# A change to a kernel

A Trainium2 kernel in raw Bass. Each change is traced through the code before it is run; then its result is given, and at the end why.

## The inputs

From the reference program:

~~~python
kernel_name = 'mk_adj_ffn_d1_adj_256_57b0e8'
~~~

The reference program's inputs, by name, type and shape:

~~~text
x: float32 [128, 128, 256]
adj: float32 [128, 128, 128]
L0_gnn_W: float32 [256, 256]
L0_gnn_a: float32 [512, 1]
L0_ffn_Wr: float32 [256, 8]
L0_ffn_br: float32 [8]
L0_ffn_W1: float32 [8, 256, 256]
L0_ffn_b1: float32 [8, 256]
L0_ffn_g1: float32 [8, 256]
L0_ffn_be1: float32 [8, 256]
L0_ffn_m1: float32 [8, 256]
L0_ffn_v1: float32 [8, 256]
L0_ffn_W2: float32 [8, 256, 256]
L0_ffn_b2: float32 [8, 256]
L0_ffn_g2: float32 [8, 256]
L0_ffn_be2: float32 [8, 256]
L0_ffn_m2: float32 [8, 256]
L0_ffn_v2: float32 [8, 256]
L0_ffn_Wo: float32 [8, 256, 256]
L0_ffn_bo: float32 [8, 256]
~~~

## The kernel

This version passes the check below. Parts that the changes do not touch are left out, as marked.

~~~python
from contextlib import ExitStack
import concourse.bass as bass
from concourse import mybir
F32 = mybir.dt.float32
F32R = mybir.dt.float32r
ALU = mybir.AluOpType
ACT = mybir.ActivationFunctionType
AX_X = mybir.AxisListType.X
P = 128
LN_EPS = 1e-5
ADJ_EPS = 1e-6
BN_EPS = 1e-3
# ... lines 13 to 17 left out
def adj_ffn(nc, x, adj, gnn_w, gnn_a, wr, br, w1, b1, g1, be1, m1, v1, w2, b2, g2, be2, m2, v2, wo, bo, out):
    B, N, D = x.shape
    E = wr.shape[1]
    C = D // P
    GB = 4
    T = GB * N
    G = B // GB
    HB = GB // 2
    EC = E * C
    H = T // 2
    Q = 7
# ... lines 29 to 31 left out
    out_g = out.rearrange("(g b) n d -> g n b d", b=GB)
    x1_dram = nc.dram_tensor("x1_scratch", (G, P, GB * D), F32, kind="Internal").ap()
    with ExitStack() as ctx:
        def sb(name, shape, dt=F32, stack=ctx):
            return stack.enter_context(nc.sbuf_tensor(name, shape, dt))
        def sem(name, stack=ctx):
            return stack.enter_context(nc.semaphore(name))
# ... lines 39 to 45 stand in the diff
        w_lo = sb("w_lo", [P, E, C, D], F32R)
# ... lines 47 to 54 stand in the diff
        wr_sb = sb("wr_sb", [P, C, E])
        br_sb = sb("br_sb", [P, E])
        bo_sb = sb("bo_sb", [E, D])
        w_bc = sb("w_bc", [P, E, P])
        h2 = sb("h2", [P, C, T])
        resb = sb("resb", [P, GB, D])
        x1 = [h2[:, :, :].rearrange("p c (t n) -> p (c t) n", n=D),
              w_bc[:, :, :].rearrange("p (b t) n -> p b (t n)", b=GB)]
        acc = resb
        x1t = sb("x1t", [P, GB, D])
        xs = sb("xs", [P, Q + 1, H])
        xq_hi = sb("xq_hi", [P, Q, H], F32R)
        xq_lo = sb("xq_lo", [P, Q, H], F32R)
        ps_wide = ctx.enter_context(nc.psum_tensor("ps_wide", [P, 2 * C, T], F32))
        ps_l1 = ps_wide[:, 0:C, :]
        ps_l2 = ps_wide[:, C:2 * C, :]
# ... lines 71 to 77 stand in the diff
        xT_ready = sem("xT_ready")
        xs_copied = sem("xs_copied")
# ... lines 80 to 84 left out
        def load_x1(sp, t):
            wait(sp, xT_ready, t)
            sp.dma_start(x1t[:, :, :].rearrange("p b d -> p (b d)"), x1_dram[t]).then_inc(x1_loaded, 16)
        def tile_normalise(dve, t, graphs):
            dve.wait_ge(x1_loaded, 16 * (t + 1))
            for b4 in graphs:
                last = nc.vector.tensor_scalar(x1t[:, b4, :], x1t[:, b4, :], mean_all[:, t, b4:b4 + 1],
                                               rstd_all[:, t, b4:b4 + 1], ALU.subtract, ALU.mult)
            last.then_inc(xn_ready, 1)
# ... lines 94 to 107 left out
        def tile_sums(pool, t):
            pool.wait_ge(xs_copied, t + 1)
            nc.gpsimd.tensor_tensor(xs[:, T1, :], xs[:, B12, :], xs[:, B11, :], ALU.subtract).then_inc(xs_sum, 1)
            nc.gpsimd.tensor_tensor(xs[:, T3, :], xs[:, B22, :], xs[:, B12, :], ALU.subtract).then_inc(xs_sum, 1)
            pool.wait_ge(xs_sum, 4 * t + 2)
            nc.gpsimd.tensor_tensor(xs[:, T2, :], xs[:, B22, :], xs[:, T1, :], ALU.subtract).then_inc(xs_sum, 1)
            pool.wait_ge(xs_sum, 4 * t + 3)
            nc.gpsimd.tensor_tensor(xs[:, T4, :], xs[:, B21, :], xs[:, T2, :], ALU.subtract).then_inc(xs_sum, 1)
        def tile_high(act, t, group):
            act.wait_ge(xs_sum, 4 * (t + 1))
            q = slice(*X_GROUPS[group])
            nc.scalar.activation(xq_hi[:, q, :], xs[:, q, :], ACT.Copy).then_inc(xqhi_done, 1)
        def tile_low(dve, t, group):
            dve.wait_ge(xqhi_done, 3 * t + group + 1)
            q = slice(*X_GROUPS[group])
            nc.vector.tensor_tensor(xq_lo[:, q, :], xs[:, q, :], xq_hi[:, q, :].bitcast(F32),
                                    ALU.subtract).then_inc(xqlo_done, 1)
# ... lines 125 to 131 left out
        def add_group(g):
            p = g % 2
            for b4 in range(GB):
                last = nc.vector.scalar_tensor_tensor(out=acc[:, b4, :], in0=x1[p][:, b4, :],
                                                      scalar=rstd_all[:, g, b4:b4 + 1], in1=acc[:, b4, :],
                                                      op0=ALU.mult, op1=ALU.add)
            last.then_inc(acc_done, 1)
        with ExitStack() as sa:
            def sba(name, shape, dt=F32):
                return sb(name, shape, dt, sa)
            def ps(name, shape):
                return sa.enter_context(nc.psum_tensor(name, shape, F32))
# ... lines 144 to 153 stand in the diff
            st = [sba(f"st_{i}", [P, 2 * GB, 6]) for i in range(2)]
            sum1 = sba("sum1", [P, 2 * GB])
            dif1 = sba("dif1", [P, 2 * GB])
            var1 = sba("var1", [P, 2 * GB])
            sqr1 = sba("sqr1", [P, 2 * GB])
            ve1 = sba("ve1", [P, 2 * GB])
            two_means = sba("two_means", [P, GB])
            mean_w = sba("mean_w", [P, P])
            xnT = sba("xnT", [P, C, T])
            wh = [sba(f"wh{i}", [P, GB, D + 2]) for i in range(2)]
            neg_m = sba("neg_m", [P, GB])
# ... lines 165 to 176 left out
            ps_s = ps("ps_s", [P, GB, N])
# ... lines 178 to 182 left out
            wq_done = sem("wq_done", sa)
            w_hi_done = sem("w_hi_done", sa)
            w_done = sem("w_done", sa)
# ... lines 186 to 195 stand in the diff
            res_loaded = [sem(f"res_loaded{i}", sa) for i in range(2)]
            adj_loaded = [sem(f"adj_loaded{i}", sa) for i in range(2)]
# ... lines 198 to 201 left out
            dev_done = sem("dev_done", sa)
            mean_w_set = sem("mean_w_set", sa)
            col_mean_ready = sem("col_mean_ready", sa)
            gw_centred = sem("gw_centred", sa)
# ... lines 206 to 208 left out
            wh_copied = sem("wh_copied", sa)
# ... lines 210 to 215 left out
            p_done = sem("p_done", sa)
# ... lines 217 to 230 left out
            def num(g):
                return 2 * g[0] + g[1]
            def ago(g, n):
                q = g[1] - n
                return (g[0] + q // 2, q % 2)
            def exists(g):
                return not isinstance(g[0], int) or 0 <= num(g) < G
# ... lines 238 to 246 left out
            def is_step(g, n):
                return isinstance(g[0], int) and num(g) == n
# ... lines 249 to 254 left out
            def _(sp):
                def load_x(g):
                    p = g[1]
                    wait(sp, xnT_ready, 2 * (num(g) - 1))
                    wait(sp, bnst1, num(g) - 1)
# ... lines 260 to 266 stand in the diff
                        sp.dma_start(bn_rows[:, layer, i, :],
                                     r.rearrange("e (c p) -> (e c) p", p=P)).then_inc(small_loaded, 16)
                sp.dma_start(wr_sb[:, :, :], wr.rearrange("(c p) e -> p c e", p=P)).then_inc(small_loaded, 16)
                sp.dma_start(br_sb[:, :], br.partition_broadcast(P)).then_inc(small_loaded, 16)
                sp.dma_start(bo_sb[:, :], bo).then_inc(small_loaded, 16)
                def step(g, layer):
                    p = g[1]
                    if layer == 1 and p == 0:
                        e = g[0] - K0
                        sp.wait_ge(wq_done, e + 1)
# ... lines 277 to 279 left out
                    if layer == 2:
                        i = second(g)
                        sp.wait_ge(wq_done, E + 1)
# ... lines 283 to 296 left out
                    if exists(g):
                        wait(sp, p_done, 2 * (num(g) - 1))
# ... lines 299 to 308 left out
                for i in range(2 * K2, G + 3):
                    step((i // 2, i % 2), 0)
            @block.gpsimd
# ... lines 312 to 319 stand in the diff
                nc.gpsimd.affine_select(out=ident[:, :], in_=ident[:, :], compare_op=ALU.not_equal, fill=1.0,
                                        base=0, pattern=[[-1, P]], channel_multiplier=1).then_inc(setup_done, 1)
                pool.wait_ge(setup_done, 1)
                def deviations(k):
                    p = k[1]
                    m = ago(k, 3)
                    cols = slice(0 if exists(k) else GB, 2 * GB if exists(m) else GB)
# ... lines 327 to 331 left out
                    wait(pool, dev_done, num(k))
                    nc.gpsimd.tensor_tensor(dif1[:, cols], st[p][:, cols, 1], st[p][:, cols, 4],
                                            ALU.subtract).then_inc(var1_step, 1)
                    nc.gpsimd.tensor_tensor(sum1[:, cols], st[p][:, cols, 2], st[p][:, cols, 5],
                                            ALU.add).then_inc(var1_step, 1)
                    if with_x1:
                        nc.gpsimd.tensor_tensor(two_means[:, :], st[p][:, GB:, 1], st[p][:, GB:, 4],
                                                ALU.add).then_inc(two_means_done, 1)
                    pool.wait_ge(var1_step, 4 * num(k) + 2)
                    nc.gpsimd.tensor_tensor(sqr1[:, cols], dif1[:, cols], dif1[:, cols], ALU.mult).then_inc(var1_step, 1)
                    nc.gpsimd.tensor_scalar(var1[:, cols], sum1[:, cols], 4.0 / D, 4.0 * LN_EPS, ALU.mult,
                                            ALU.add).then_inc(var1_step, 1)
                    if with_x1:
                        pool.wait_ge(two_means_done, num(m) + 1)
                        nc.gpsimd.tensor_tensor(mean_all[:, num(m), :], two_means[:, :], half_cols[:, :],
                                                ALU.mult).then_inc(mean2_done, 1)
                    pool.wait_ge(var1_step, 4 * num(k) + 4)
                    nc.gpsimd.tensor_tensor(ve1[:, cols], var1[:, cols], sqr1[:, cols], ALU.add).then_inc(ve1_done, 1)
# ... lines 350 to 352 left out
                    nc.gpsimd.tensor_tensor(dev[:, num(k), cols], ve1[:, cols], minus_half[:, cols],
                                            ALU.pow).then_inc(dev_done, 1)
                def batch_norm_constants():
# ... lines 356 to 359 left out
                    nc.gpsimd.tensor_scalar(bn_tmp[:, 0], bn_in[:, :, 4, :], BN_EPS, None, ALU.add).then_inc(bn_step, 1)
                    nc.gpsimd.tensor_tensor(bn_tmp[:, 2], bn_in[:, :, 1, :], bn_in[:, :, 3, :],
                                            ALU.subtract).then_inc(bn_step, 1)
# ... lines 363 to 365 left out
                    nc.gpsimd.tensor_tensor(scale, bn_in[:, :, 0, :], bn_tmp[:, 1], ALU.mult).then_inc(bn_step, 1)
                    pool.wait_ge(bn_step, 5)
                    nc.gpsimd.tensor_tensor(bn_tmp[:, 3], bn_tmp[:, 2], scale, ALU.mult).then_inc(bn_step, 1)
                    pool.wait_ge(bn_step, 6)
# ... lines 370 to 375 stand in the diff
                        pool.wait_ge(w_loaded, 32 * (e + 1))
                        nc.gpsimd.tensor_tensor(ws[:, 1, :], ws[:, Q, :], ws[:, 4, :], ALU.add).then_inc(wq_sum, 1)
                        nc.gpsimd.tensor_tensor(ws[:, 5, :], ws[:, 0, :], ws[:, Q, :],
                                                ALU.subtract).then_inc(wq_sum, 1)
                        pool.wait_ge(wq_sum, 4 * e + 2)
                        nc.gpsimd.tensor_tensor(ws[:, 3, :], ws[:, 1, :], ws[:, 0, :],
                                                ALU.subtract).then_inc(wq_sum, 1)
                        pool.wait_ge(wq_sum, 4 * e + 3)
                        nc.gpsimd.tensor_tensor(ws[:, 6, :], ws[:, 2, :], ws[:, 3, :],
                                                ALU.subtract).then_inc(wq_sum, 1)
                    if layer == 1 and g[1] == 1:
                        e = g[0] - K0
                        pool.wait_ge(wq_hi_done, e + 1)
                        nc.gpsimd.tensor_tensor(wq_lo[:, e, :, :], w_stage[:, 0:Q, :],
                                                wq_hi[:, e, :, :].bitcast(F32), ALU.subtract).then_inc(wq_done, 1)
                    if layer == 2:
                        i = second(g)
                        pool.wait_ge(w_hi_done, i + 1)
                        nc.gpsimd.tensor_tensor(w_lo[:, i, :, :].rearrange("p c n -> p (c n)"),
                                                w_half[g[1]],
                                                w_hi[:, i, :, :].rearrange("p c n -> p (c n)").bitcast(F32),
                                                ALU.subtract).then_inc(w_done, 1)
                    h = ago(g, 4)
                    if exists(h) and not is_step(h, G - 2) and not is_step(h, G - 1):
                        pool.wait_ge(x1s_high_done, num(h) + 1)
                        wait(pool, acc_high_done, num(h))
                        nc.gpsimd.tensor_tensor(acc[:, HB:, :], acc[:, HB:, :], x1s_high[:, :, :],
                                                ALU.add).then_inc(acc_high_done, 1)
# ... lines 404 to 424 stand in the diff
                    if exists(a):
                        act.wait_ge(s2b_ready, num(a) + 1)
                        wait(act, l_done, num(a))
                        for b4 in range(GB):
                            last = nc.scalar.activation(s_sb[:, b4, :], ps_s[:, b4, :], ACT.Identity,
                                                        bias=wh[a[1]][:, b4, D:D + 1])
                        last.then_inc(s_done, 1)
                    h = ago(g, 4)
                    if exists(h) and not is_step(h, G - 2) and not is_step(h, G - 1):
                        act.wait_ge(dev_done, num(h) + 4)
# ... lines 435 to 439 left out
                    if layer == 1 and p == 1:
                        e = g[0] - K0
                        act.wait_ge(wq_sum, 4 * (e + 1))
                        nc.scalar.activation(wq_hi[:, e, :, :], w_stage[:, 0:Q, :], ACT.Copy).then_inc(wq_hi_done, 1)
                    if exists(a):
                        act.wait_ge(neg_m_done, num(a) + 1)
                        wait(act, p_done, 2 * num(a))
# ... lines 447 to 450 left out
                    if layer == 2:
                        i = second(g)
                        act.wait_ge(w2_loaded[p], 16 * (g[0] - K1 + 1))
                        nc.scalar.activation(w_hi[:, i, :, :].rearrange("p c n -> p (c n)"),
                                             w_half[p], ACT.Copy).then_inc(w_hi_done, 1)
                    if exists(g):
                        act.wait_ge(wh_ready, 2 * num(g) + 1)
                        act.wait_ge(dev_done, num(g) + 1)
# ... lines 459 to 464 left out
                        last.then_inc(wh_copied, 1)
                    if is_step(g, BN_STEP - 1):
                        act.wait_ge(bn_T, 1)
                        nc.scalar.activation(bn_in[:, :, :, :].rearrange("p l i k -> p (l i) k"), ps_bn,
                                             ACT.Copy).then_inc(bn_copied, 1)
                    nxt = ago(g, -1)
# ... lines 471 to 475 left out
                    if exists(a):
                        act.wait_ge(pT_ready, num(a) + 1)
                        wait(act, h_ready, num(a))
                        nc.scalar.activation(pT[:, :, :], ps_pT[:, :, :], ACT.Copy).then_inc(pT_copied, 1)
                    if exists(nxt) and not is_step(nxt, 0):
                        wait(act, wh_ready, 2 * num(nxt))
                        for c in range(C):
                            act.wait_ge(xnT_ready, C * num(nxt) + c + 1)
                            nc.scalar.activation(xnT[:, c, :], ps_xT[:, c, :], ACT.Copy).then_inc(xnT_copied, 1)
# ... lines 485 to 488 left out
            def _(dve):
                def stats_1(g, b4):
                    if b4 == 0:
                        dve.wait_ge(x_loaded[g[1]], 16 * (g[0] + 1))
                    part = nc.vector.bn_stats(st[g[1]][:, b4, :], x_sb[g[1]][:, b4, :])
                    if b4 == GB - 1:
                        part.then_inc(bnst1, 1)
                def stats_2(g, b4):
                    if b4 == 0:
                        wait(dve, dev_done, num(g) + 2)
                        dve.wait_ge(x1_done, num(g) + 1)
# ... lines 500 to 508 stand in the diff
                    b = ago(g, 2)
                    h = ago(g, 4)
                    r = a[1]
# ... lines 512 to 518 stand in the diff
                        if b4 == 0:
                            dve.wait_ge(dev_done, num(h) + 4)
                            dve.wait_ge(acc_low_done, num(h) + 1)
                        part = nc.vector.scalar_tensor_tensor(out=acc[:, b4, :], in0=x1[h[1]][:, b4, :],
                                                              scalar=rstd_all[:, num(h), b4:b4 + 1],
                                                              in1=acc[:, b4, :], op0=ALU.mult, op1=ALU.add)
                        if b4 == HB - 1:
# ... lines 526 to 528 left out
                    if exists(b):
                        dve.wait_ge(p_done, 2 * num(b) + 2)
                    if exists(a):
                        dve.wait_ge(s_done, num(a) + 1)
                        wait(dve, e_done, num(a))
                        nc.vector.scalar_tensor_tensor(out=l_sb[:, :, :], in0=s_sb[:, :, :], scalar=SLOPE,
                                                       in1=s_sb[:, :, :], op0=ALU.mult,
                                                       op1=ALU.max).then_inc(l_done, 1)
                    if exists(b):
                        nc.vector.reciprocal(rinv[:, :], rowsum[:, :]).then_inc(rinv_done, 1)
                    if exists(a):
# ... lines 540 to 549 stand in the diff
                        dve.wait_ge(res_loaded[q], 16 * (b[0] + 1))
                        wait(dve, x1_stored[q], 16 * b[0])
                        wait(dve, x1s_high_done, num(b) - 1)
                        if with_acc:
                            dve.wait_ge(acc_low_done, num(h) + 2)
                        for b4 in range(GB):
                            if b4 == HB:
# ... lines 557 to 563 left out
                    if exists(a):
# ... lines 565 to 568 left out
                        for b4 in range(GB):
                            last = nc.vector.scalar_tensor_tensor(out=p_sb[:, b4, :], in0=adj_sb[r][:, b4, :],
                                                                  scalar=ADJ_EPS, in1=e_sb[:, b4, :], op0=ALU.add,
# ... lines 572 to 578 stand in the diff
                    if with_stats:
                        stats_2(b, 0)
                    if with_stats:
# ... lines 582 to 589 stand in the diff
                def next_rows(g):
                    pe.wait_ge(x_loaded[g[1]], 16 * (g[0] + 1))
                    for c in range(C):
                        wait(pe, (x1_low_done, x1_done)[c], num(ago(g, 3)) + 1)
                        for b4 in range(GB):
# ... lines 595 to 620 stand in the diff
                            mm = nc.tensor.matmul(ps_wide[:, b4, 0:D + 2], xnT[:, c, b4 * N:(b4 + 1) * N],
                                                  gw[:, c, :], start=(c == 0), stop=(c == C - 1))
                    return mm
                def step(g, layer):
                    a = ago(g, 1)
                    b = ago(g, 2)
                    nxt = ago(g, -1)
                    if exists(b):
                        pe.wait_ge(pT_copied, num(b) + 1)
                        wait(pe, x1_done, num(b))
                        if is_step(g, G):
                            pe.wait_ge(xs_copied, 1)
                        for b4 in range(GB):
                            if b4 % HB == 0 and exists(g):
                                pe.wait_ge(xnT_copied, C * num(g) + b4 // HB + 1)
                            last = nc.tensor.matmul(ps_h[:, b4, :], pT[:, b4, :], wh[b[1]][:, b4, 0:D], start=True,
                                                    stop=True)
# ... lines 638 to 645 stand in the diff
                        project(g, range(HB)).then_inc(wh_ready, 1)
                        project(g, range(HB, GB)).then_inc(wh_ready, 1)
# ... lines 648 to 653 stand in the diff
                            if b4 % HB == 0:
                                pe.wait_ge(p_done, 2 * num(a) + b4 // HB + 1)
                            last = nc.tensor.transpose(ps_pT[:, b4, :], p_sb[:, b4, :], ident[:, :])
                        last.then_inc(pT_ready, 1)
                    if exists(nxt) and not is_step(nxt, 0):
                        next_rows(nxt)
                    if exists(g):
                        pe.wait_ge(wh_copied, num(g) + 1)
# ... lines 662 to 666 left out
                    if is_step(g, BN_STEP - 1):
                        pe.wait_ge(small_loaded, 16 * N_SMALL)
                        for r in range(10):
                            last = nc.tensor.transpose(ps_bn[:, r, :], bn_rows[:, r // 5, r % 5, :],
                                                       ident[0:EC, 0:EC])
                        last.then_inc(bn_T, 1)
                over_groups(pe, step)
        with ExitStack() as sbk:
            def sbb(name, shape, dt=F32):
# ... lines 676 to 682 stand in the diff
            feat = sbb("feat", [P, D])
            featT = sbb("featT", [P, C, P])
            logits = sbb("logits", [P, E])
            neg_max = sbb("neg_max", [P, 1])
            e_w = sbb("e_w", [P, E])
            e_sum = sbb("e_sum", [P, 1])
# ... lines 689 to 700 left out
            wo_lo = sbb("wo_lo", [P, E, C, D], F32R)
            ps_y = psb("ps_y", [P, GB, D])
            ps_t = psb("ps_t", [P, C * T])
            ps_t_x = ps_t[:, :].rearrange("p (c n) -> p c n", c=C)
            def semb(name):
                return sem(name, sbk)
# ... lines 707 to 712 stand in the diff
            feat_sum_done = semb("feat_sum_done")
            feat_done = semb("feat_done")
# ... lines 715 to 738 left out
            l2_done = semb("l2_done")
            r2_done = semb("r2_done")
# ... lines 741 to 743 left out
            y_done = semb("y_done")
            res_loaded_b = semb("res_loaded_b")
            resb_done = semb("resb_done")
            out_stored = semb("out_stored")
            UNITS = E * G
            LEAD = 3
# ... lines 750 to 766 left out
            def starts(u, n):
                return isinstance(u[0], int) and uno(u) == n
            block = sbk.enter_context(nc.Block())
            @block.sync
            def _(sp):
                for p in range(2):
                    sp.wait_ge(x1_stored[p], 16 * (G // 2))
# ... lines 774 to 779 left out
                def body(t, last):
                    wait(sp, out_stored, 16 * t)
# ... lines 782 to 804 stand in the diff
                                        ALU.mult).then_inc(mean_rstd_done, 1)
                for e in range(E):
                    pool.wait_ge(w3_hi_done, e + 1)
                    nc.gpsimd.tensor_tensor(wo_lo[:, e, :, :].rearrange("p c n -> p (c n)"), w_half[e % 2],
                                            wo_hi[:, e, :, :].rearrange("p c n -> p (c n)").bitcast(F32),
                                            ALU.subtract).then_inc(w3_done, 1)
                def body(t, last):
                    pool.wait_ge(res_loaded_b, 16 * (t + 1))
                    for half in range(2):
                        g = slice(half * HB, (half + 1) * HB)
                        pool.wait_ge(y_done, 2 * E * t + half + 1)
                        nc.gpsimd.tensor_tensor(resb[:, g, :], resb[:, g, :], ysum[:, g, :],
                                                ALU.add).then_inc(resb_done, 1)
# ... lines 818 to 824 left out
            def _(act):
# ... lines 826 to 841 left out
                def high_2(u):
                    act.wait_ge(r2_done, C * (uno(u) + 1))
                    wait(act, l3_done, 2 * (uno(u) - 1))
                    nc.scalar.activation(h2_hi[u[1] % 2][:, :, :], h2[:, :, :], ACT.Copy).then_inc(hi2_done, 1)
                def step(t, n):
                    new, prev, old = unit(t, n), unit(t, n - 1), unit(t, n - 2)
# ... lines 848 to 853 left out
                    if starts(new, 2):
                        act.wait_ge(featT_ready, 1)
                        nc.scalar.activation(featT[:, :, :], ps_t[:, 0:D].rearrange("p (c n) -> p c n", c=C),
                                             ACT.Copy, scale=2.0 / B).then_inc(featT_copied, 1)
                    if starts(new, 3):
                        act.wait_ge(w_nodeT_ready, 1)
                        nc.scalar.activation(w_nodeT[:, :], ps_t[0:E, 0:P], ACT.Copy).then_inc(w_nodeT_copied, 1)
# ... lines 861 to 870 left out
                    if starts(new, 3):
                        act.wait_ge(bias_ready, 1)
                        nc.scalar.activation(bias_out[:, :], ps_t[:, T:T + D], ACT.Copy).then_inc(bias_out_done, 1)
# ... lines 874 to 880 left out
                        tile_high(act, unit(t, n + 1)[0], 1)
                    if starts(new, 2):
# ... lines 883 to 888 stand in the diff
                    if isinstance(new[0], int) and uno(new) < E // 2:
                        for e in range(2 * uno(new), 2 * uno(new) + 2):
                            act.wait_ge(w3_loaded[e % 2], 16 * (e // 2 + 1))
                            nc.scalar.activation(wo_hi[:, e, :, :].rearrange("p c n -> p (c n)"), w_half[e % 2],
                                                 ACT.Copy).then_inc(w3_hi_done, 1)
# ... lines 894 to 907 stand in the diff
                    wait(dve, lo1_done, uno(u))
                    nc.vector.scalar_tensor_tensor(out=z[:, 1, :].rearrange("p (t n) -> p t n", n=H),
                                                   in0=ps_l1[:, :, H:T], scalar=bn_cols[:, 0, C * e + 1:C * e + 2],
                                                   in1=v[:, 2:3, :].to_broadcast([P, 2, H]), op0=ALU.mult,
                                                   op1=ALU.add).then_inc(z2_done, 1)
                def sum_1(u):
# ... lines 914 to 916 left out
                    nc.vector.scalar_tensor_tensor(out=z[:, 0, :], in0=ps_l1[:, 1, :],
                                                   scalar=bn_cols[:, 0, C * e:C * e + 1],
                                                   in1=v[:, 0:2, :].rearrange("p t n -> p (t n)"), op0=ALU.mult,
                                                   op1=ALU.add).then_inc(z1_done, 1)
                def low_1(u):
                    dve.wait_ge(hi1_done, uno(u) + 1)
                    nc.vector.scalar_tensor_tensor(out=h1_lo[:, :, :], in0=z[:, :, :], scalar=0.0,
                                                   in1=h1_hi[:, :, :].bitcast(F32), op0=ALU.max,
                                                   op1=ALU.subtract).then_inc(lo1_done, 1)
                def low_2(u):
                    dve.wait_ge(hi2_done, uno(u) + 1)
                    nc.vector.tensor_tensor(h2_lo[u[1] % 2][:, :, :], h2[:, :, :],
                                            h2_hi[u[1] % 2][:, :, :].bitcast(F32),
                                            ALU.subtract).then_inc(lo2_done, 1)
                def add_expert(u, half):
# ... lines 932 to 940 left out
                    dst = ysum if e == 0 else resb
                    old = bias_out[:, None, :].to_broadcast([P, HB, D]) if e == 0 else resb[:, g, :]
# ... lines 943 to 950 stand in the diff
                    dve.wait_ge(acc_done, 2)
                    nc.vector.tensor_reduce(feat_sum[:, :], acc[:, :, :].rearrange("p b d -> p d b"), AX_X,
                                            ALU.add).then_inc(feat_sum_done, 1)
                    dve.wait_ge(feat_sum_done, 1)
                    nc.vector.tensor_scalar(feat[:, :], feat_sum[:, :], mean_sum[:, :], None,
                                            ALU.subtract).then_inc(feat_done, 1)
                def gate_logits():
                    dve.wait_ge(logits_ready, 1)
                    nc.vector.tensor_tensor(logits[:, :], ps_t[:, T:T + E], br_sb[:, :],
                                            ALU.add).then_inc(logits_done, 1)
# ... lines 961 to 963 left out
                def gate_weights():
# ... lines 965 to 969 left out
                    nc.vector.tensor_scalar(w_node[:, :], e_w[:, :], e_rinv[:, :], None,
                                            ALU.mult).then_inc(w_node_done, 1)
                def step(t, n):
                    new, prev, old = unit(t, n), unit(t, n - 1), unit(t, n - 2)
# ... lines 974 to 1004 left out
            def _(pe):
                def strassen(out_ps, e, q, start, stop):
                    terms = ((wq_hi, xq_hi), (wq_lo, xq_hi), (wq_hi, xq_lo))
                    for n, (w, x) in enumerate(terms):
                        mm = nc.tensor.matmul(out_ps, w[:, e, q, :], x[:, q, :], start=start and n == 0,
                                              stop=stop and n == len(terms) - 1, skip_group_check=True)
# ... lines 1011 to 1016 stand in the diff
                    e = u[1]
                    hi, lo = h2_hi[e % 2], h2_lo[e % 2]
                    per_bank = T // D
                    wait(pe, y_done, 2 * uno(u) - 1 + half)
                    for b4 in range(half * HB, (half + 1) * HB):
# ... lines 1022 to 1028 left out
                def step(t, n):
                    new, prev, done = unit(t, n), unit(t, n - 1), unit(t, n - LEAD)
# ... lines 1031 to 1053 left out
                    if starts(new, 3):
                        pe.wait_ge(w_node_done, 1)
                        nc.tensor.transpose(ps_t[0:E, 0:P], w_node[:, :], ident[:, :]).then_inc(w_nodeT_ready, 1)
# ... lines 1057 to 1066 left out
                    if starts(new, 3):
                        pe.wait_ge(w_nodeT_copied, 1)
                        nc.tensor.matmul(ps_t[:, T:T + D], w_nodeT[:, :], bo_sb[:, :], start=True,
# ... lines 1070 to 1075 stand in the diff
                            pe.wait_ge(xqlo_done, 3 * tile + 3)
                        strassen(a_sum, e, 5, False, True).then_inc(p7_done, 1)
                    if exists_unit(prev):
                        pe.wait_ge(lo1_done, uno(prev) + 1)
                        wait(pe, r2_done, C * uno(prev))
                        layer_2(prev, 0)
                        layer_2(prev, 1)
                    if e == 3 and exists_unit(unit(t, n + E - 3)):
                        wait(pe, xs_copied, unit(t, n + E - 3)[0])
# ... lines 1085 to 1090 stand in the diff
                over_tiles(pe, step)
_INS = ["x", "adj", "L0_gnn_W", "L0_gnn_a", "L0_ffn_Wr", "L0_ffn_br", "L0_ffn_W1", "L0_ffn_b1", "L0_ffn_g1",
        "L0_ffn_be1", "L0_ffn_m1", "L0_ffn_v1", "L0_ffn_W2", "L0_ffn_b2", "L0_ffn_g2", "L0_ffn_be2", "L0_ffn_m2",
# ... lines 1094 to 1108 left out
~~~

## The check

Each version is built for the chip and then run in the instruction-level simulator with its race detector on. The run must end, and the outputs must be finite and agree with the reference within bounds. A version can fail by a data race, a semaphore race, a deadlock, NaN or inf, wrong values, a read of memory that it has not written, or a refusal by the build. The simulator fills memory that was never written with NaN and refuses most reads of bytes that still belong to an earlier tile. The race detector takes semaphore waits and drains, with what follows from them, as order. Queue order serves between TensorE's matmuls and transposes, except in the row-tile case below; on another engine it does not order a compute instruction's write after an earlier compute instruction's read, whatever the distance. It also counts as data races, when nothing orders them, two engines on one PSUM bank and 32-partition quadrant, reads included; two matmuls from different row tiles of one tiling mode into one bank and quadrant; and two Pool instructions in which different Q7 cores both read or both write the same 16 partitions, the cores being counted from each operand's start partition. A wait on an engine's compute instruction covers its earlier compute instructions. Most reads of SBUF or PSUM bytes last written under another tensor's name are refused, padding included.

## Change 1, to the kernel above

~~~diff
--- before.py
+++ after.py
@@ -39,7 +39,6 @@
         ident = sb("ident", [P, P])
         minus_half = sb("minus_half", [P, 2 * EC])
         half_cols = sb("half_cols", [P, GB])
-        ones_cols = sb("ones_cols", [P, GB])
         wq_hi = sb("wq_hi", [P, E, Q, P], F32R)
         wq_lo = sb("wq_lo", [P, E, Q, P], F32R)
         w_hi = sb("w_hi", [P, E, C, D], F32R)
@@ -47,8 +46,7 @@
         w_stage = sb("w_stage", [P, Q + 1, P])
         w_half = [w_stage[:, 2 * C * i:2 * C * (i + 1), :].rearrange("p q n -> p (q n)") for i in range(2)]
         bn_cols = sb("bn_cols", [P, 4, EC])
-        last_st = sb("last_st", [P, GB, 6])
-        last_mv = sb("last_mv", [P, GB, 2])
+        last_st = sb("last_st", [P, 2, GB, 6])
         mean_all = sb("mean_all", [P, G, GB])
         dev = sb("dev", [P, G + 3, 2 * GB])
         rstd_all = dev[:, 3:, GB:]
@@ -71,7 +69,6 @@
         setup_done = sem("setup_done")
         x1_stored = [sem(f"x1_stored{i}") for i in range(2)]
         last_bnst = sem("last_bnst")
-        last_stats_done = sem("last_stats_done")
         acc_done = sem("acc_done")
         x1_loaded = sem("x1_loaded")
         xn_ready = sem("xn_ready")
@@ -144,10 +141,8 @@
             bn_rows = sba("bn_rows", [EC, 2, 5, P])
             bn_in = sba("bn_in", [P, 2, 5, EC])
             bn_tmp = sba("bn_tmp", [P, 4, 2, EC])
-            a_rows = sba("a_rows", [2 * C, P])
-            a_cols = sba("a_cols", [P, 2 * C])
             gw = sba("gw", [P, C, D + 2])
-            gwT = sba("gwT", [P, C, D])
+            a_bc = sba("a_bc", [P, 2, D])
             x_sb = [sba(f"x_sb{i}", [P, GB, D]) for i in range(2)]
             res = [sba(f"res{i}", [P, GB, D]) for i in range(2)]
             adj_sb = [sba(f"adj_sb{i}", [P, GB, N]) for i in range(2)]
@@ -186,10 +181,8 @@
             proj_loaded = sem("proj_loaded", sa)
             small_loaded = sem("small_loaded", sa)
             bn_step = sem("bn_step", sa)
-            proj_T = sem("proj_T", sa)
-            proj_T_copied = sem("proj_T_copied", sa)
             va_ready = sem("va_ready", sa)
-            va_copied = sem("va_copied", sa)
+            va_mean_ready = sem("va_mean_ready", sa)
             bn_T = sem("bn_T", sa)
             bn_copied = sem("bn_copied", sa)
             x_loaded = [sem(f"x_loaded{i}", sa) for i in range(2)]
@@ -260,7 +253,8 @@
                     sp.dma_start(x_sb[p][:, :, :], x_g[num(g)]).then_inc(x_loaded[p], 16)
                 load_x((0, 0))
                 sp.dma_start(gw[:, :, 0:D], gnn_w.rearrange("(c p) n -> p c n", p=P)).then_inc(proj_loaded, 16)
-                sp.dma_start(a_rows[:, :], gnn_a.rearrange("(r p) o -> r (p o)", p=P)).then_inc(proj_loaded, 16)
+                sp.dma_start(a_bc[:, :, :].rearrange("p k n -> p (k n)"),
+                             gnn_a.rearrange("n o -> (n o)").partition_broadcast(P)).then_inc(proj_loaded, 16)
                 load_x((0, 1))
                 for layer, rows in enumerate(((g1, b1, be1, m1, v1), (g2, b2, be2, m2, v2))):
                     for i, r in enumerate(rows):
@@ -312,8 +306,7 @@
             def _(pool):
                 nc.gpsimd.memset(ident[:, :], 0.0).then_inc(bn_step, 1)
                 nc.gpsimd.memset(minus_half[:, :], -0.5).then_inc(w_done, 2)
-                nc.gpsimd.memset(half_cols[:, :], 0.5)
-                nc.gpsimd.memset(ones_cols[:, :], 1.0).then_inc(wq_done, 1)
+                nc.gpsimd.memset(half_cols[:, :], 0.5).then_inc(wq_done, 1)
                 nc.gpsimd.memset(mean_w[:, :], 2.0 / D).then_inc(mean_w_set, 1)
                 nc.gpsimd.memset(acc[:, :, :], 0.0).then_inc(acc_low_done, 1)
                 pool.wait_ge(bn_step, 1)
@@ -370,6 +363,9 @@
                     nc.gpsimd.tensor_tensor(shift, bn_tmp[:, 3], bn_in[:, :, 2, :], ALU.add)
                     nc.gpsimd.tensor_tensor(bn_cols[:, 0, :], bn_cols[:, 0, :], bn_cols[:, 0, :], ALU.add)
                 def step(g, layer):
+                    a = ago(g, 1)
+                    if exists(a):
+                        pool.wait_ge(p_done, 2 * num(a) + 2)
                     if layer == 1 and g[1] == 0:
                         e = g[0] - K0
                         ws = w_stage
@@ -404,21 +400,17 @@
                     if is_step(g, G - 1):
                         tile_sums(pool, 0)
                     nxt = ago(g, -1)
-                    if exists(nxt) or is_step(g, G - 1) or is_step(g, G):
+                    if exists(nxt) or is_step(g, G - 1):
                         deviations(nxt)
                     if is_step(g, BN_STEP):
                         batch_norm_constants()
                 over_groups(pool, step)
             @block.scalar
             def _(act):
+                act.wait_ge(mean_w_set, 1)
+                nc.scalar.activation(neg_m[:, :], mean_w[:, 0:GB], ACT.Exp)
                 act.wait_ge(xnT_ready, C)
                 nc.scalar.activation(xnT[:, :, :], ps_xT, ACT.Copy).then_inc(xnT_copied, C)
-                act.wait_ge(proj_T, 1)
-                nc.scalar.activation(gwT[:, :, :], ps_wide[:, 1:1 + C, 0:D], ACT.Copy)
-                nc.scalar.activation(a_cols[:, :], ps_s[:, 0, 0:2 * C], ACT.Copy).then_inc(proj_T_copied, 1)
-                act.wait_ge(va_ready, 1)
-                nc.scalar.activation(gw[:, :, D:D + 2], ps_s[:, 1, 0:2 * C].rearrange("p (c k) -> p c k", k=2),
-                                     ACT.Copy).then_inc(va_copied, 1)
                 def step(g, layer):
                     p = g[1]
                     a = ago(g, 1)
@@ -500,9 +492,23 @@
                     part = nc.vector.bn_stats(st[1 - g[1]][:, GB + b4, :], x1[g[1]][:, b4, :])
                     if b4 == GB - 1:
                         part.then_inc(bnst2, 1)
+                for b4 in range(GB):
+                    stats_1((0, 0), b4)
+                dve.wait_ge(proj_loaded, 2 * 16)
+                for c in range(C):
+                    for k in range(2):
+                        last = nc.vector.scalar_tensor_tensor(
+                            out=x1t[:, 2 * c + k, :], in0=gw[:, c, 0:D], scalar=1.0, in1=a_bc[:, k, :], op0=ALU.mult,
+                            op1=ALU.mult, accum_out=gw[:, c, D + k:D + k + 1])
+                last.then_inc(va_ready, 1)
+                dve.wait_ge(va_ready, 1)
                 dve.wait_ge(col_mean_ready, 1)
                 nc.vector.scalar_tensor_tensor(out=gw[:, :, 0:D], in0=gw[:, :, 0:D], scalar=2.0,
                                                in1=ps_wide[:, 0:1, 0:D].to_broadcast([P, C, D]), op0=ALU.mult,
+                                               op1=ALU.subtract).then_inc(gw_centred, 1)
+                dve.wait_ge(va_mean_ready, 1)
+                nc.vector.scalar_tensor_tensor(out=gw[:, :, D:D + 2], in0=gw[:, :, D:D + 2], scalar=2.0,
+                                               in1=ps_wide[:, 1:2, 0:2].to_broadcast([P, C, 2]), op0=ALU.mult,
                                                op1=ALU.subtract).then_inc(gw_centred, 1)
                 def step(g, layer):
                     a = ago(g, 1)
@@ -512,7 +518,7 @@
                     q = b[1]
                     nxt = ago(g, -1)
                     with_acc = exists(h) and not is_step(h, G - 2) and not is_step(h, G - 1)
-                    with_stats = exists(b) and not is_step(b, G - 1)
+                    with_stats = exists(b) and not is_step(b, G - 2) and not is_step(b, G - 1)
                     def add_part(b4):
                         if not with_acc:
                             return
@@ -540,10 +546,6 @@
                         dve.wait_ge(l_done, num(a) + 1)
                         nc.vector.tensor_reduce(neg_m[:, :], l_sb[:, :, :], AX_X, ALU.max,
                                                 negate=True).then_inc(neg_m_done, 1)
-                    if is_step(g, G - 2):
-                        dve.wait_ge(dev_done, 4)
-                        tile_normalise(dve, 0, range(HB))
-                        tile_normalise(dve, 0, range(HB, GB))
                     if exists(b):
                         dve.wait_ge(h_low_ready, num(b) + 1)
                         dve.wait_ge(rinv_done, num(b) + 1)
@@ -572,7 +574,11 @@
                                                                   op1=ALU.mult, accum_out=rowsum[:, b4:b4 + 1])
                             if b4 % HB == HB - 1:
                                 last.then_inc(p_done, 1)
-                    if exists(nxt):
+                    if is_step(g, G - 2):
+                        dve.wait_ge(dev_done, 4)
+                        tile_normalise(dve, 0, range(HB))
+                        tile_normalise(dve, 0, range(HB, GB))
+                    if exists(nxt) and not is_step(nxt, 0):
                         wait(dve, dev_done, num(nxt) - 1)
                         for b4 in range(GB):
                             stats_1(nxt, b4)
@@ -582,8 +588,10 @@
                         for b4 in range(1, GB):
                             stats_2(b, b4)
                     if is_step(g, G):
-                        for group in range(3):
-                            tile_low(dve, 0, group)
+                        tile_low(dve, 0, 0)
+                        tile_low(dve, 0, 1)
+                    if is_step(g, G + 1):
+                        tile_low(dve, 0, 2)
                 over_groups(dve, step)
             @block.tensor
             def _(pe):
@@ -595,26 +603,24 @@
                             last = nc.tensor.transpose(ps_xT[:, c, b4 * N:(b4 + 1) * N],
                                                        x_sb[g[1]][:, b4, c * P:(c + 1) * P], ident[:, :])
                         last.then_inc(xnT_ready, 1)
+                pe.wait_ge(mean_w_set, 1)
+                for _ in range(7):
+                    nc.tensor.matmul(ps_wide[:, 3, 0:P], mean_w[:, :], mean_w[:, :], start=True, stop=True)
                 pe.wait_ge(setup_done, 1)
                 next_rows((0, 0))
-                pe.wait_ge(mean_w_set, 1)
                 pe.wait_ge(proj_loaded, 2 * 16)
                 for c in range(C):
                     last = nc.tensor.matmul(ps_wide[:, 0, 0:D], mean_w[:, :], gw[:, c, 0:D], start=(c == 0),
                                             stop=(c == C - 1))
                 last.then_inc(col_mean_ready, 1)
-                pe.wait_ge(gw_centred, 1)
-                for m in range(C):
-                    for c in range(C):
-                        nc.tensor.transpose(ps_wide[:, 1 + m, c * P:(c + 1) * P], gw[:, c, m * P:(m + 1) * P], ident[:, :])
-                nc.tensor.transpose(ps_s[:, 0, 0:2 * C], a_rows[:, :], ident[0:2 * C, 0:2 * C]).then_inc(proj_T, 1)
-                pe.wait_ge(proj_T_copied, 1)
-                a_pair = a_cols[:, :].rearrange("p (k m) -> p m k", k=2)
+                pe.wait_ge(va_ready, 1)
                 for c in range(C):
-                    for m in range(C):
-                        last = nc.tensor.matmul(ps_s[:, 1, 2 * c:2 * c + 2], gwT[:, m, c * P:(c + 1) * P],
-                                                a_pair[:, m, :], start=(m == 0), stop=(m == C - 1))
-                last.then_inc(va_ready, 1)
+                    last = nc.tensor.matmul(ps_wide[:, 1, 0:2], mean_w[:, :], gw[:, c, D:D + 2], start=(c == 0),
+                                            stop=(c == C - 1))
+                last.then_inc(va_mean_ready, 1)
+                def keep_clock(n):
+                    for _ in range(n):
+                        nc.tensor.matmul(ps_wide[:, 0, 0:D], ident[:, :], gw[:, 0, 0:D], start=True, stop=True)
                 def project(g, graphs):
                     for b4 in graphs:
                         for c in range(C):
@@ -638,8 +644,10 @@
                             if b4 == HB - 1:
                                 last.then_inc(h_low_ready, 1)
                         last.then_inc(h_ready, 1)
+                    if is_step(g, G + 1):
+                        keep_clock(4)
                     if is_step(g, 0):
-                        pe.wait_ge(va_copied, 1)
+                        pe.wait_ge(gw_centred, 2)
                     if exists(g):
                         pe.wait_ge(xnT_copied, C * (num(g) + 1))
                         wait(pe, wh_copied, num(g))
@@ -648,6 +656,9 @@
                     if is_step(g, G - 1):
                         pe.wait_ge(x1_done, num(b) + 1)
                         tile_transpose(pe, 0, ps_x0)
+                    if is_step(g, G):
+                        pe.wait_ge(wh_copied, G)
+                        keep_clock(5)
                     if exists(a):
                         wait(pe, pT_copied, num(a))
                         for b4 in range(GB):
@@ -676,7 +687,12 @@
                 return sb(name, shape, dt, sbk)
             def psb(name, shape):
                 return sbk.enter_context(nc.psum_tensor(name, shape, F32))
-            last_ve = sbb("last_ve", [P, GB])
+            last_dif = sbb("last_dif", [P, 2, GB])
+            last_sum = sbb("last_sum", [P, 2, GB])
+            last_means = sbb("last_means", [P, 2, GB])
+            last_sqr = sbb("last_sqr", [P, 2, GB])
+            last_ve = sbb("last_ve", [P, 2, GB])
+            last_var = sbb("last_var", [P, 2, GB])
             mean_rstd = sbb("mean_rstd", [P, G, GB])
             feat_sum = sbb("feat_sum", [P, D])
             mean_sum = sbb("mean_sum", [P, 1])
@@ -707,6 +723,7 @@
             w3_loaded = [semb(f"w3_loaded{i}") for i in range(2)]
             w3_hi_done = semb("w3_hi_done")
             w3_done = semb("w3_done")
+            last_step = semb("last_step")
             last_ve_done = semb("last_ve_done")
             last_rstd_done = semb("last_rstd_done")
             mean_rstd_done = semb("mean_rstd_done")
@@ -782,23 +799,42 @@
                     sp.dma_start(resb[:, :, :].rearrange("p b d -> p (b d)"), x1_dram[t]).then_inc(res_loaded_b, 16)
                     if not last:
                         load_x1(sp, t + 2)
-                    sp.wait_ge(y_done, 2 * E * (t + 1))
-                    sp.dma_start(out_g[t], resb[:, :, :]).then_inc(out_stored, 16)
+                    if isinstance(t, int) and t == G - 1:
+                        sp.wait_ge(y_done, 2 * E * G - 1)
+                        sp.dma_start(out_g[t, :, 0:HB, :], resb[:, 0:HB, :]).then_inc(out_stored, 16)
+                        sp.wait_ge(y_done, 2 * E * G)
+                        sp.dma_start(out_g[t, :, HB:GB, :], resb[:, HB:GB, :]).then_inc(out_stored, 16)
+                    else:
+                        sp.wait_ge(y_done, 2 * E * (t + 1))
+                        sp.dma_start(out_g[t], resb[:, :, :]).then_inc(out_stored, 16)
                 body(0, False)
                 with sp.Fori(1, G - 2) as t:
                     body(t, False)
                 body(G - 2, True)
                 body(G - 1, True)
-                sp.wait_ge(out_stored, 16 * G)
+                sp.wait_ge(out_stored, 16 * (G + 1))
             @block.gpsimd
             def _(pool):
-                p = (G - 1) % 2
-                pool.wait_ge(last_stats_done, 1)
-                nc.gpsimd.tensor_scalar(last_ve[:, :], last_mv[:, :, 1], 4.0, 4.0 * LN_EPS, ALU.mult,
+                pool.wait_ge(last_bnst, 1)
+                nc.gpsimd.tensor_tensor(last_dif[:, :, :], last_st[:, :, :, 1], last_st[:, :, :, 4],
+                                        ALU.subtract).then_inc(last_step, 1)
+                nc.gpsimd.tensor_tensor(last_sum[:, :, :], last_st[:, :, :, 2], last_st[:, :, :, 5],
+                                        ALU.add).then_inc(last_step, 1)
+                nc.gpsimd.tensor_tensor(last_means[:, :, :], last_st[:, :, :, 1], last_st[:, :, :, 4],
+                                        ALU.add).then_inc(last_step, 1)
+                pool.wait_ge(last_step, 3)
+                nc.gpsimd.tensor_tensor(last_sqr[:, :, :], last_dif[:, :, :], last_dif[:, :, :],
+                                        ALU.mult).then_inc(last_step, 1)
+                nc.gpsimd.tensor_scalar(last_ve[:, :, :], last_sum[:, :, :], 4.0 / D, 4.0 * LN_EPS, ALU.mult,
+                                        ALU.add).then_inc(last_step, 1)
+                nc.gpsimd.tensor_scalar(mean_all[:, G - 2:G, :], last_means[:, :, :], 0.5, None,
+                                        ALU.mult).then_inc(last_step, 1)
+                pool.wait_ge(last_step, 6)
+                nc.gpsimd.tensor_tensor(last_var[:, :, :], last_ve[:, :, :], last_sqr[:, :, :],
                                         ALU.add).then_inc(last_ve_done, 1)
-                nc.gpsimd.tensor_tensor(mean_all[:, G - 1, :], last_mv[:, :, 0], ones_cols[:, :], ALU.mult)
                 pool.wait_ge(last_ve_done, 1)
-                nc.gpsimd.tensor_tensor(rstd_all[:, G - 1, :], last_ve[:, :], minus_half[:, 0:GB],
+                nc.gpsimd.tensor_tensor(rstd_all[:, G - 2:G, :], last_var[:, :, :],
+                                        minus_half[:, 0:2 * GB].rearrange("p (i b) -> p i b", i=2),
                                         ALU.pow).then_inc(last_rstd_done, 1)
                 pool.wait_ge(last_rstd_done, 1)
                 nc.gpsimd.tensor_tensor(mean_rstd[:, :, :], mean_all[:, :, :], rstd_all[:, :, :],
@@ -883,6 +919,8 @@
                         act.wait_ge(neg_max_done, 1)
                         nc.scalar.activation(e_w[:, :], logits[:, :], ACT.Exp, bias=neg_max[:, :]).then_inc(e_w_done, 1)
                     if exists_unit(prev):
+                        if starts(prev, 0):
+                            act.wait_ge(acc_done, 1)
                         relu_2(prev, 0)
                     if new[1] == E - 4 and exists_unit(unit(t, n + 4)):
                         tile_copy(act, unit(t, n + 4)[0], ps_t_x)
@@ -894,14 +932,10 @@
                 over_tiles(act, step)
             @block.vector
             def _(dve):
-                for b4 in range(GB):
-                    last = nc.vector.bn_stats(last_st[:, b4, :], x1[(G - 1) % 2][:, b4, :])
+                for i in range(2):
+                    for b4 in range(GB):
+                        last = nc.vector.bn_stats(last_st[:, i, b4, :], x1[(G - 2 + i) % 2][:, b4, :])
                 last.then_inc(last_bnst, 1)
-                dve.wait_ge(last_bnst, 1)
-                for b4 in range(GB):
-                    last = nc.vector.bn_aggr(last_mv[:, b4, :], last_st[:, b4, :])
-                last.then_inc(last_stats_done, 1)
-                add_group(G - 2)
                 def sum_2(u):
                     e = u[1]
                     dve.wait_ge(v3_done, uno(u) + 1)
@@ -943,8 +977,9 @@
                     nc.vector.scalar_tensor_tensor(out=dst[:, g, :], in0=ps_y[:, g, :], scalar=w_node[:, e:e + 1],
                                                    in1=old, op0=ALU.mult, op1=ALU.add).then_inc(y_done, 1)
                 def feature_mean():
+                    dve.wait_ge(last_rstd_done, 1)
+                    add_group(G - 2)
                     dve.wait_ge(acc_done, 1)
-                    dve.wait_ge(last_rstd_done, 1)
                     add_group(G - 1)
                     dve.wait_ge(mean_rstd_done, 1)
                     nc.vector.reduce_sum(mean_sum[:, :], mean_rstd[:, :, :].rearrange("p g b -> p (g b)"), AX_X)
@@ -1011,6 +1046,9 @@
                     return mm
                 a_sum, a_p4 = ps_l1[:, 0, 0:H], ps_l1[:, 0, H:T]
                 x_p2, x_p5 = ps_l1[:, 1, 0:H], ps_l1[:, 1, H:T]
+                def keep_clock(n):
+                    for _ in range(n):
+                        nc.tensor.matmul(ps_y[:, 0, :], wq_hi[:, 0, 0, :], xq_hi[:, 0, :], start=True, stop=True)
                 def layer_2(u, m):
                     product(ps_l2[:, m, :], u[1], h1_hi, h1_lo, m, True, True).then_inc(l2_done, 1)
                 def layer_3(u, half):
@@ -1070,6 +1108,8 @@
                                          stop=True).then_inc(bias_ready, 1)
                     if exists_unit(done):
                         layer_3(done, 1)
+                    if starts(new, 0) or starts(new, 1) or starts(new, 2):
+                        keep_clock(6)
                     if exists_unit(new):
                         pe.wait_ge(v2_done, uno(new) + 1)
                         if e == 0:
@@ -1085,6 +1125,8 @@
                         if isinstance(tile, int) and tile == 0:
                             pe.wait_ge(bias_out_done, 1)
                         tile_transpose(pe, unit(t, n + E - 3)[0], ps_t_x)
+                    if starts(new, 0):
+                        keep_clock(12)
                     if exists_unit(new):
                         pe.wait_ge(z2_done, uno(new) + 1)
                         strassen(x_p5, e, 6, False, True).then_inc(p3_done, 1)
~~~

### Trace

1. The diff, hunk by hunk.
- `ones_cols`, `last_mv`, `last_stats_done` go; `last_st` becomes [P,2,GB,6].
- `a_rows`, `a_cols`, `gwT` go and `a_bc` [P,2,D] comes. `proj_T`, `proj_T_copied`, `va_copied` go and `va_mean_ready` comes.
- SP loads `gnn_a` broadcast. `half_cols` memset carries `wq_done`.
- Pool steps first wait on `p_done`; the `deviations` call of step G goes.
- ACT prologue: an Exp into `neg_m`, projection copies gone.
- DVE prologue: `stats_1((0,0))`, four accumulating products into `x1t`/`gw`, two centrings.
- DVE steps: no statistics for b = G-2, `tile_normalise` later, `tile_low` split over steps G and G+1.
- PE: warm-ups into `ps_wide` bank 3, new mean matmul in bank 1, `keep_clock` in bank 0.
- Second phase: statistics of two groups on Pool, split final store, `add_group(G-2)` moved, ACT wait on `acc_done`, `keep_clock` into `ps_y`.

2. Projection arithmetic. The old vector was the centred, doubled `gw` times a: 2Wa - (2/D)·sum(Wa). The new one accumulates Wa for c, k = 0..1 into `gw[:, c, D + k]`. It takes the 2/D column sum over both c into `ps_wide[:, 1, 0:2]`, then forms 2·Wa minus it. The two are equal. `a_bc[:, k, :]` holds a[kD:(k+1)D], matching the old `(k m)` split. Bank 1 with two columns is legal, and the DVE operation has one PSUM input.

3. Do these accesses race on `gw`? DVE waits `proj_loaded` 32, the full total of two DMAs. The four products write columns D and D+1 and read 0:D. PE's column mean reads 0:D, and the centring waits `col_mean_ready`. PE waits `va_ready` before reading D:D+2, and DVE overwrites these after `va_mean_ready`. DVE itself waits `va_ready` between the accumulator writes and later use. The first centring reads bank 0 while PE writes bank 1: different banks. `project` waits `gw_centred` 2, so both centrings are complete before bank 0 is reused and `gw` is read.

4. `x1t` scratch in the prologue: four rows of GB = 4. The later DMA into x1t loads the stored tile 0, whose data comes from later DVE work. The storing lines are left out, but the stored data can only follow DVE's later x1 work. `tile_normalise` waits `x1_loaded` 16.

5. Is the Exp write to `neg_m` unordered with DVE's reduce? ACT writes it after `mean_w_set`. The reduce comes after `dve.wait_ge(s_done, num(a) + 1)`, incremented by a later ACT instruction, which covers the Exp. The input is initialised and finite.

6. Could Pool's wait for `p_done` 2·num(a)+2 make a cycle? At g = 0 it is skipped; at g = 1 it asks 2; at G it asks 2G, the final count. DVE supplies it in step g. Before that point DVE asks `dev_done` num(h)+4 = g, met by `deviations(g-1)` in Pool step g-2. ACT's wh copy asks num(g)+1, met in Pool step g-1. ACT's `wq_hi` step needs sums from the previous Pool step. DVE asks `x1s_high_done` g-3, given by ACT step g, which at most needs Pool step g-1. Every visible dependency points to an earlier Pool step.

7. Removed statistics. Pool step G-1 calls `deviations(G)`, with m = G-3 and slot dev[G]. DVE's last statistics are b = G-3 at step G-1, matching it. `dev_done` ends at G+1; the largest first-phase request, for h = G-3, is G+1. Accumulation excludes h = G-2 and G-1, so nobody there needs the missing slot. `stats_1((0,0))` is excluded once from the loop and run once in the prologue, so `bnst1` keeps its count.

8. `tile_normalise` moved within DVE step G-2. PE needs it for the transpose at step G-1, and DVE finishes G-2 without waiting on that. `tile_low` group 2 at G+1 is inside the loop, which ends at G+2; its request is `xqhi_done` 3.

9. First-phase clock matmuls. The initial seven use bank 3 before any reader. At step G, PE waits `wh_copied` G, so ACT has finished with projections; five matmuls overwrite bank 0. The four at G+1 follow in TensorE order. `ident` and `gw` are initialised and no longer written.

10. New Pool statistics. 4·var = 4·(M2e+M2o)/D + (me-mo)² and mean = (me+mo)/2, which is the formula of `deviations`. Waits at `last_step` 3 and 6 cover each producer. `last_var` is waited on before the power, and `last_rstd_done` covers the mean write before `mean_rstd`. Slices G-2:G and the eight `minus_half` values have shape [P,2,GB]. All operands are SBUF, start at partition 0, and use the same core ownership. The added bytes are a few hundred at most, while the first phase shrinks.

11. Is h2 overwritten while x1[0] is pending? DVE takes both groups' statistics first, then waits `last_rstd_done`, adds G-2 and waits `acc_done` 1 before adding G-1. ACT's first `relu_2` waits `acc_done` 1, covering both reads of x1[0]. Could this cycle? The accumulation itself needs only Pool's rstd, which needs only `last_bnst`. The call site of `feature_mean` is left out, so its position against earlier DVE waits cannot be checked. The printed lines show no cycle.

12. Second-phase clock matmuls. `ps_y[:, 0, :]` is 256 fp32 columns, matching H = 256, and the stationary is 128 by 128. They run only for units 0, 1 and 2. `layer_3` first runs with LEAD = 3, and its results alone release DVE reads, so no reader shares the bank. Tile 0's `xq_hi` was fully produced in the first phase, as three `tile_low` waits require. The batch of twelve falls between accumulations of `ps_l1`; the Trainium skill puts the written bits per bank and quadrant, and `ps_y` is another bank, so the partial sums survive.

13. Final store. The last unit's low half brings `y_done` to 2EG-1, the high half to 2EG. The low DMA reads `resb[:, 0:HB]` while DVE writes the other half. Completion is 16(G-1)+32 = 16(G+1), the new final wait, so shared counts cannot release it early.

14. Setup on Pool: `half_cols` now itself increments `wq_done` by the same 1, so the offset used by SP stays.

15. The riskiest new access is the delayed read of x1[0] against ACT's h2 write, closed by `act.wait_ge(acc_done, 1)`. The remaining risk is the unprinted call position. The forecast is a clean run.

Verdict before the run: it passes the check (chance of passing: 80 in 100).

### Result

The version passed the check. It also gave the right result on a Trainium2 chip.

## Why change 1 passed

A near version failed with a data race:

~~~text
RaceCondition: Single-core race (core 0)
WRITE(h2) without proper synchronization with prior op READ(h2) which is DVE instruction #685, but this WRITE is only synchronized with DVE instructions through #684.
Prior Instruction I-3811 : DVE TensorScalarPtr wait:S[last_rstd_done]>=1 out=[dt.float32@resb_set:[[1024, 128], [1, 256]]] in=[dt.float32@h2_set:[[1024, 128], [1, 256]], dt.float32@dev_set+268:[[280, 128], [1, 1]], dt.float32@resb_set:[[1024, 128], [1, 256]]] op0=AluOpType.mult reverse0=False op1=AluOpType.add reverse1=False apply_transpose=False is_tensor_scalar_addr=False is_scalar_tensor_tensor=True is_tensor_tensor_scan=False negate_second_output=False 
[cut]
~~~

From that version to this one:

~~~diff
--- before.py
+++ after.py
@@ -920,4 +920,6 @@
                         nc.scalar.activation(e_w[:, :], logits[:, :], ACT.Exp, bias=neg_max[:, :]).then_inc(e_w_done, 1)
                     if exists_unit(prev):
+                        if starts(prev, 0):
+                            act.wait_ge(acc_done, 1)
                         relu_2(prev, 0)
                     if new[1] == E - 4 and exists_unit(unit(t, n + 4)):
~~~

The weak place is `x1[0]`, a view of `h2`. The change moves `add_group(G - 2)` from the start of the second DVE block into `feature_mean`, after `dve.wait_ge(last_rstd_done, 1)`. ACT's first `relu_2` writes `h2`. Its waits no longer necessarily cover that DVE read, since DVE may issue other work that feeds ACT before `feature_mean`. The added `act.wait_ge(acc_done, 1)` under `starts(prev, 0)` restores the order. `acc_done` is raised by the last instruction of `add_group(G - 2)`, and a wait on it covers the four reads and the earlier `bn_stats`.

The near version differs only in lacking that wait. Its message names a DVE read of `h2_set` that carries `wait:S[last_rstd_done]>=1` and accumulates into `resb_set`. The scalar at `dev_set+268` with row 280 gives G = 32, group 30 = G - 2 and b4 = 0, so it is the first add. The write to `h2` is ordered only through DVE #684, one short of #685. The writer's text is cut; likely it is ACT's `relu_2(prev, 0)`. The deciding rule, that an unordered write after a read is a race, comes from the check's text and the message.

`add_group(G - 1)` reads `w_bc`, so the first `acc_done` suffices for `h2`.

The trace in hindsight. The forecast was right. Step 11 decided it: it named the delayed `x1[0]` read against the `h2` write and the `acc_done` wait that closes it, and the near version's run confirms the risk. Step 11 rested in part on the left-out call site of `feature_mean`; the result settles that doubt, since no cycle arose. Step 4 rested on left-out store lines for tile 0, and the clean race check settles that too. The chip run gave the right result as well.

To carry over. When a read of an aliased buffer is moved later on one engine, look for the first write to that buffer under its other name on another engine, and check that a wait there covers the last moved read.
